# Weighted edge aggregation onto nodes, projection, residual add and layer normalisation

A Trainium2 kernel in raw Bass, and a series of changes to it. Each change is traced through the code, then its result is given.

The kernel sums weighted source rows and edge attributes per destination node, projects the sums, adds them to the centred `x` and normalises each row. The first `UNITS` units of 2048 edges are gathered: Pool issues one indirect DMA per tile into four `rows` slots, TensorE sums them by one-hot matrices, and VectorE adds the resulting windows into `sums`. The other edges go in groups of at most 18 tiles: VectorE builds one-hots, TensorE counts them into `count_ps`, ScalarE copies the counts out, and `sum_x` multiplies them with the resident `x_tab`. A step handles one group and one or two units, while edge indices are prepared and transposed in batches of four units ahead of use. Semaphores such as `gathered`, `counted`, `added` and `batch_turned` order the engines, and a chunk-wise branch handles inputs that are not narrow.

## The inputs

The reference program's inputs, by name, type and shape:

~~~text
x: float32 [12500, 64]
src: int32 [400000]
dst: int32 [400000]
edge_attr_64: float32 [400000, 64]
edge_weight1: float32 [400000, 1]
L0_gnn_node_w: float32 [64, 64]
L0_gnn_review_w: float32 [64, 64]
~~~

## The kernel

This version passes the check below. Parts that the changes do not touch are left out, as marked.

~~~python
from collections import namedtuple
from contextlib import ExitStack
import concourse.bass as bass
from concourse import mybir
ALU = mybir.AluOpType
ACT = mybir.ActivationFunctionType
F32 = mybir.dt.float32
F16 = mybir.dt.float16
BF16 = mybir.dt.bfloat16
I32 = mybir.dt.int32
U32 = mybir.dt.uint32
AX_X = mybir.AxisListType.X
P = 128
LO_BITS = 7
TILES = 25
CHUNK_SLOTS = 2
PARTS = 5
PART_BUFS = 3
WIN = 128
WIN_SHIFT = 7
GT = 18
HOT_BUFS = 3
SPAN = 7
UT = 16
SLOTS = 4
BATCH = 4
CYCLE = 16
UNITS = 116
STEPS = (2, 1, 2, 1, 2, 2, 1, 2, 1, 2)
LATE_UNITS = 4
QUARTERS = 4
LEAD = 8
AT_FIRST = 0.09
AT_TILE = 0.034
PAD = 32
BEGUN = 2
FAR = -1000.0
LN_EPS = 1e-5
def build(nc, x, src, dst, attr, weight, node_w, review_w, out):
    NODES, F = x.shape
    EDGES = src.shape[0]
    CHUNK = P * TILES
    ALL_CHUNKS = EDGES // CHUNK
    GROUP = GT * P
    UNIT = UT * P
    COUNTED_FROM = UNITS * UNIT
    COUNTED = (EDGES - COUNTED_FROM) // P
    GROUPS = (COUNTED - 1) // GT + 1
    GT0 = COUNTED - (GROUPS - 1) * GT
    PER_PART = TILES // PARTS
    NS = GT * SPAN
    HI = (NODES - 1) // P + 1
    HALF = HI * SPAN // 2
    ROUND_GROUPS = len(STEPS)
    ROUNDS = (GROUPS - 1) // ROUND_GROUPS - 1
    BT = BATCH * UT
    BATCHES = UNITS // BATCH
    QUADS = P // PAD
    BLOCKS_U = UT // QUADS
# ... lines 60 to 65 left out
    MAX_WINDOWS = (NODES - 1) // WIN + 1
    ALL_WINDOWS = MAX_WINDOWS * ALL_CHUNKS
    late_rows = range(((UNITS - LATE_UNITS) * UNIT * NODES // EDGES - WIN) // P,
                      (UNITS * UNIT * NODES // EDGES + 2 * WIN) // P + 1)
    LATE_NODES = (late_rows[0] * P, (late_rows[-1] + 1) * P)
    J = 8
# ... lines 72 to 74 left out
    BLOCKS = len(blocks)
    late = [b for b, (h, _) in enumerate(blocks) if h in late_rows]
    early = [b for b in range(BLOCKS) if b not in late]
    ACT_BLOCKS = len(early) // 2 + 1
    assert late_rows[-1] + 1 < NODES // P and late_rows[0] > 0
    BY_P = NODES // P
    G_DST_DMAS = 1 + (GT - 1) // GT0 + 1
    with ExitStack() as ctx:
        def sb(name, shape, dt=F32):
            return ctx.enter_context(nc.sbuf_tensor(name, shape, dt))
        def ps(name, shape, dt=F32):
            return ctx.enter_context(nc.psum_tensor(name, shape, dt))
        def sem(name):
            return ctx.enter_context(nc.semaphore(name))
# ... lines 89 to 137 left out
        def part(at, np_, shape, dt=F32):
            size = 1
            for n in shape:
                size *= n
            flat = room[0:np_, at:at + size]
            flat = flat.bitcast(dt) if dt != F32 else flat
            return at + size, flat.rearrange("p (a b) -> p a b", a=shape[0])
# ... lines 145 to 197 left out
        REL_COL = (W0 + 1) * GT
# ... lines 199 to 269 left out
        def by_partition(dram, c):
            return dram[bass.ds(c * CHUNK, CHUNK)].rearrange("(p k) -> p k", k=TILES)
        def tiles_of(g):
            return GT0 if isinstance(g, int) and g == 0 else GT
        def edges_of(g):
            if isinstance(g, int) and g == 0:
                return bass.ds(COUNTED_FROM, GT0 * P)
            return bass.ds(COUNTED_FROM + GT0 * P + (g - 1) * GROUP, GROUP)
        def tiles_before(g):
            return 0 if isinstance(g, int) and g == 0 else (g - 1) * GT + GT0
        weights = weight.rearrange("e a -> (e a)")
        def is_narrow(eng):
            return eng.value_load(flag_tab[0:1, 0:1], min_val=0, max_val=1)
        def is_calm(eng):
            return eng.value_load(flag_tab[0:1, 1:2], min_val=0, max_val=1)
        Unit = namedtuple("Unit", "u i b r")
        Batch = namedtuple("Batch", "q buf stage k")
        Step = namedtuple("Step", "g units batch added")
        def unit_at(r, i):
            return Unit(r * CYCLE + i, i % CYCLE, r * BATCH + i // BATCH, r)
        def batch_at(r, c):
            return Batch(r * BATCH + c, c % BATCH, c % 2, r * (BATCH // 2) + c // 2)
        def round_steps(r):
            i, adds = 0, r * (CYCLE + ROUND_GROUPS) + 1
            for n, size in enumerate(STEPS):
                units = [unit_at(r, k) for k in range(i, i + size)]
                begun = [k // BATCH for k in range(i, i + size) if k % BATCH == 0]
                batch = batch_at(r, begun[0] + 2) if begun else None
                if isinstance(r, int) and batch and batch.q >= BATCHES:
                    batch = None
                yield Step(r * ROUND_GROUPS + n + 1, units, batch, adds)
                i += size
                adds += size + 1
        last_units = [unit_at(ROUNDS + 1, i) for i in range(LATE_UNITS)]
        last_adds = (ROUNDS + 1) * (CYCLE + ROUND_GROUPS) + 1
        def each_unit(eng, do):
            with eng.Fori(0, ROUNDS + 1) as r:
                for i in range(CYCLE):
                    do(unit_at(r, i))
            for unit in last_units:
                do(unit)
        def at_chunk_slot(c):
            return c, c % CHUNK_SLOTS, c // CHUNK_SLOTS
        def each_chunk(eng, do):
            with eng.Fori(0, ALL_CHUNKS // CHUNK_SLOTS) as r:
                for s in range(CHUNK_SLOTS):
                    do(r * CHUNK_SLOTS + s, s, r)
            assert ALL_CHUNKS % CHUNK_SLOTS == 1
            return do(*at_chunk_slot(ALL_CHUNKS - 1))
        @block.sync
        def _(sp):
            def load_batch(batch):
                if not isinstance(batch.q, int) or batch.q >= 2:
                    sp.wait_ge(batch_turned, batch.q - 1)
                edges = bass.ds(batch.q * (BT * P), BT * P)
                for n, dram in enumerate((src, dst)):
# ... lines 326 to 329 left out
            def load_attr(unit):
                s = unit.i % SLOTS
                if not isinstance(unit.u, int) or unit.u >= SLOTS:
                    sp.wait_ge(unit_summed, unit.u - SLOTS + 1 + BEGUN)
                sp.dma_start(rows[:, s, :, F:2 * F],
                             attr[bass.ds(unit.u * UNIT, UNIT), :].rearrange("(t e) f -> e t f", e=P)
                             ).then_inc(attr_landed[s], 16)
            def load_unit(unit):
                if unit.i % BATCH == 0:
                    c = unit.i // BATCH
                    batch = Batch(unit.b + 1, (c + 1) % BATCH, (c + 1) % 2, None)
                    if not isinstance(unit.b, int) or 2 <= batch.q < BATCHES:
                        load_batch(batch)
                load_attr(unit)
            def load_chunk(c, s, r):
                sp.wait_ge(slot_free[s], r + 1)
                sp.dma_start(src_sb[:, s, :], by_partition(src, c)).then_inc(src_landed[s], 16)
                sp.dma_start(dst_sb[:, s, :], by_partition(dst, c)).then_inc(edge_landed[s], 16)
                sp.dma_start(w_sb[:, s, :], by_partition(weights, c)).then_inc(edge_landed[s], 16)
                sp.dma_start(chunk_rows[:, s, :, F:2 * F],
                             attr[bass.ds(c * CHUNK, CHUNK), :].rearrange("(p k) f -> p k f", k=TILES)
                             ).then_inc(edge_landed[s], 16)
            for c in range(2):
                load_batch(batch_at(0, c))
            sp.dma_start(u_dst, dst[0:COUNTED_FROM].rearrange("(u t e) -> u t e", t=UT, e=P)).then_inc(u_dst_loaded, 16)
            sp.dma_start(g_dst[1:GROUPS, :, :], dst[COUNTED_FROM + GT0 * P:EDGES].rearrange(
                "(g t e) -> g t e", t=GT, e=P)).then_inc(g_dst_loaded, 16)
# ... lines 357 to 373 left out
            with sp.Else():
                for s in range(SLOTS):
                    sp.wait_ge(attr_landed[s], 16)
                    sp.wait_ge(gathered[s], 16 * UT)
                sp.dma_start(dst_i[:, 0, :], dst.rearrange("(c e) -> c e", e=CHUNK)).then_inc(chunk_dst_loaded, 16)
                each_chunk(sp, load_chunk)
# ... lines 380 to 385 left out
                whole = min(j, BY_P - h0)
                if whole:
                    sp.dma_start(out[h0 * P:(h0 + whole) * P, :].rearrange("(h l) f -> l h f", l=P),
                                 x_tab[:, h0:h0 + whole, :]).then_inc(stored, 16)
                if whole < j:
                    sp.dma_start(out[BY_P * P:NODES, :], x_tab[0:NODES - BY_P * P, BY_P, :]).then_inc(stored, 16)
            sp.wait_ge(stored, 16 * (sum(h0 < BY_P for h0, _ in blocks) + (BY_P < HI)))
        @block.gpsimd
        def _(pool):
            def wait_progress(unit, quarter):
                steps_ahead, at = divmod(((unit.i * QUARTERS + quarter - LEAD) * ROUND_GROUPS) / (CYCLE * QUARTERS), 1)
                g = unit.r * ROUND_GROUPS + int(steps_ahead) + 1
                if isinstance(g, int) and (g < 1 or g >= GROUPS):
                    return
                t = int((at - AT_FIRST) / AT_TILE)
                if at < AT_FIRST:
                    pool.wait_ge(x_summed, g)
                elif t < GT:
                    pool.wait_ge(counted, tiles_before(g) + t + 1)
                elif not isinstance(g, int) or g + 1 < GROUPS:
                    pool.wait_ge(turned, g + 2)
            def gather_unit(unit):
                s, c = unit.i % SLOTS, unit.i // BATCH
                pool.wait_ge(src_ready, unit.b + 1)
                if not isinstance(unit.u, int) or unit.u >= SLOTS:
                    pool.wait_ge(unit_summed, unit.u - SLOTS + 1 + BEGUN)
                for t in range(UT):
                    if t % (UT // QUARTERS) == 0:
                        wait_progress(unit, t // (UT // QUARTERS))
                        pool.sem_inc(gathers_begun, 1)
                    k = unit.i % BATCH * UT + t
                    pool.indirect_dma_start(
                        out=rows[:, s, t, 0:F], out_offset=None, in_=x,
                        in_offset=bass.IndirectOffsetOnAxis(ap=src_cols[:, c, k:k + 1].bitcast(U32), axis=0),
                    ).then_inc(gathered[s], 16)
            def gather_chunk(c, s, r):
                pool.wait_ge(src_landed[s], (r + 1) * 16)
                pool.wait_ge(slot_free[s], r + 1)
                pool.sem_inc(gathers_begun, 1)
                for k in range(TILES):
                    pool.indirect_dma_start(
# ... lines 427 to 479 left out
            with pool.Else():
                for s in range(SLOTS):
                    pool.wait_ge(attr_landed[s], 16)
                    pool.wait_ge(gathered[s], 16 * UT)
                each_chunk(pool, gather_chunk)
            for n, b in enumerate((early + late)[ACT_BLOCKS:]):
# ... lines 486 to 491 left out
        def _(dve):
            steps = 0
            def step(ins):
                nonlocal steps
                steps += 1
                ins.then_inc(dve_step, 1)
                dve.wait_ge(dve_step, steps)
            def prepare_batch(batch):
                dve.wait_ge(batch_landed[batch.stage], (batch.k + 1) * 48)
                if not isinstance(batch.q, int) or batch.q >= 1:
                    dve.wait_ge(batch_turned, batch.q)
                src_i, dst_i = stage[batch.stage][:, 0, :], stage[batch.stage][:, 1, :]
                dve.tensor_reduce(unit_first[:, :], dst_i, AX_X, ALU.min).then_inc(batch_step, 1)
                dve.tensor_copy(unit_src[:, :], src_i)
                dve.wait_ge(batch_step, batch.q + 1)
                dve.tensor_scalar(unit_rel[:, :], dst_i, unit_first[:, 0:1], None, ALU.subtract)
                dve.tensor_scalar(first_at[:, :, :], first_mask[:, :, :], unit_first[:, 0:1], None, ALU.mult
                                  ).then_inc(batch_prepared, 1)
            def take_src(batch):
                dve.wait_ge(batch_read, batch.q + 1)
                dve.tensor_copy(src_cols[:, batch.buf, :], batch_ps[:, 0:BT]).then_inc(src_ready, 1)
            def make_unit_hot(unit):
                h, k = unit.i % 2, unit.i % BATCH * UT
                dve.wait_ge(batch_read, unit.b + 1)
                dve.wait_ge(unit_summed, unit.u - 1 + BEGUN)
                hot = unit_hot[h][:, :, 0:SPAN]
                rel, w = (rel_cols[:, unit.i // BATCH, n, k:k + UT].unsqueeze(2).to_broadcast([P, UT, SPAN])
                          for n in range(2))
                dve.tensor_tensor(hot, column[:, 0:SPAN].unsqueeze(1).to_broadcast([P, UT, SPAN]), rel, ALU.is_equal
                                  ).then_inc(unit_hot_made, 1)
                dve.wait_ge(unit_hot_made, unit.u * 2 + 1)
                dve.tensor_tensor(hot, hot, w, ALU.mult).then_inc(unit_hot_made, 1)
            def make_slot_hot(unit):
                k = unit.i % BATCH * BLOCKS_U
                dve.wait_ge(batch_read, unit.b + 1)
                dve.wait_ge(unit_multiplied, unit.u - 1 + BEGUN)
                dve.tensor_tensor(slot_hot[unit.i % 2][:, :, :],
                                  column[:, :].unsqueeze(1).to_broadcast([P, BLOCKS_U, WIN]),
                                  slot_dst[:, unit.i // BATCH, k:k + BLOCKS_U].unsqueeze(2).to_broadcast(
                                      [P, BLOCKS_U, WIN]), ALU.is_equal).then_inc(slot_hot_made, 1)
            def copy_unit(unit):
                dve.wait_ge(unit_summed, unit.u + 1 + BEGUN)
                dve.tensor_copy(unit_slots[unit.i % 2][:, :], unit_ps[:, :]).then_inc(unit_copied, 1)
            def add_unit(unit, before):
                base = dve.value_load(unit_tab[0:1, bass.ds(unit.u, 1)], min_val=0, max_val=NODES - 1)
                dve.wait_ge(added, before)
                dve.wait_ge(unit_multiplied, unit.u + 1 + BEGUN)
                dve.tensor_tensor(sums[:, bass.ds(base, WIN)], sums[:, bass.ds(base, WIN)], unit_window_ps, ALU.add
                                  ).then_inc(added, 1)
            def add_chunk(c, s, r, first=None):
                base = dve.value_load(base_tab[0:1, 0, bass.ds(c, 1)], min_val=0, max_val=NODES - 1)
                if first is None:
                    first = dve.value_load(window_tab[0:1, 0, bass.ds(c, 1)], min_val=0, max_val=ALL_WINDOWS)
                until = dve.value_load(window_tab[0:1, 0, bass.ds(c + 1, 1)], min_val=0, max_val=ALL_WINDOWS)
                dve.wait_ge(edge_landed[s], (r + 1) * 48)
                dve.wait_ge(left_ready, first + c + 1)
                dve.tensor_scalar(dst_left[:, 0, :], dst_sb[:, s, :], lo_all[:, 0, bass.ds(c, 1)], None, ALU.subtract
                                  ).then_inc(left_ready, 1)
                with dve.Fori(first, until) as w:
                    dve.wait_ge(left_ready, w + c + 2)
                    for q in range(PARTS):
                        if q >= PART_BUFS:
                            dve.wait_ge(part_used[q - PART_BUFS], w + 1)
                        for i in range(PER_PART):
                            k = q * PER_PART + i
                            made = dve.tensor_scalar(scatter[:, q % PART_BUFS, i * WIN:(i + 1) * WIN], column[:, :],
                                                     dst_left[:, 0, k:k + 1], w_sb[:, s, k:k + 1],
                                                     ALU.is_equal, ALU.mult)
                        made.then_inc(scatter_ready[q], 1)
                    dve.wait_ge(window_summed, w + 1)
                    dve.wait_ge(window_added, w + 1)
                    dve.tensor_scalar(dst_left[:, 0, :], dst_left[:, 0, :], float(WIN), None, ALU.subtract
                                      ).then_inc(left_ready, 1)
                    to = nc.s_assert_within(
                        base + (w - first) * WIN, 0, NODES - 1, skip_runtime_bounds_check_because=
                        "a chunk's last window begins at or before its largest dst, which is a node")
                    dve.tensor_tensor(sums[:, bass.ds(to, WIN)], sums[:, bass.ds(to, WIN)],
                                      window_ps[:, 0:WIN], ALU.add).then_inc(window_added, 1)
                dve.sem_inc(slot_free[s], 1)
                return until
# ... lines 572 to 594 left out
            def prepare(g):
                nt = tiles_of(g)
                dve.wait_ge(g_rows_landed, (g + 1) * 48)
                if not (isinstance(g, int) and g == 0):
                    dve.wait_ge(turned, g)
                src_i, dst_i, w_i = g_idx[0:nt, 0, :], g_idx[0:nt, 1, :], g_w[0:nt, :]
                cut, pack, parts = w_cut[0:nt, :, :], packed[0:nt, :, :], hi_lo[0:nt, :, :]
                dve.tensor_reduce(tile_first[0:nt, :], dst_i, AX_X, ALU.min).then_inc(prep_step, 1)
                dve.tensor_scalar(parts[:, 0, :], src_i, LO_BITS, None, ALU.arith_shift_right)
                dve.tensor_scalar(parts[:, 1, :], src_i, P - 1, None, ALU.bitwise_and)
                dve.tensor_copy(cut[:, 0, :], w_i).then_inc(prep_step, 1)
                dve.wait_ge(prep_step, 5 * g + 2)
                dve.tensor_scalar(pack[:, REL, :], dst_i, tile_first[0:nt, 0:1], None, ALU.subtract)
                dve.tensor_tensor(pack[:, W1, :], w_i, cut[:, 0, :], ALU.subtract).then_inc(prep_step, 1)
                dve.wait_ge(prep_step, 5 * g + 3)
                dve.tensor_copy(cut[:, 1, :], pack[:, W1, :]).then_inc(prep_step, 1)
                dve.scalar_tensor_tensor(pack[:, KEY, :], parts[:, 0, :], float(SPAN), pack[:, REL, :],
                                         ALU.mult, ALU.add)
                dve.tensor_copy(pack[:, LO, :], parts[:, 1, :]).then_inc(prep_step, 1)
                dve.wait_ge(prep_step, 5 * g + 5)
                dve.tensor_tensor(pack[:, W2, :], pack[:, W1, :], cut[:, 1, :], ALU.subtract
                                  ).then_inc(prepared, 1)
            def make_hot(g, tiles):
                n0 = tiles_before(g)
                for t in tiles:
                    h = t % HOT_BUFS
                    if t >= HOT_BUFS:
                        dve.wait_ge(counted, n0 + t - HOT_BUFS + 1)
                    dve.tensor_scalar(hot_key[h][:, :], count16[:, :], cols[:, KEY, t:t + 1], None, ALU.is_equal)
                    made = dve.scalar_tensor_tensor(
                        hot_lo[h][:, :, :], count16[:, 0:P].unsqueeze(1).to_broadcast([P, 3, P]), cols[:, LO, t:t + 1],
                        cols[:, W1:W0 + 1, t].unsqueeze(2).to_broadcast([P, 3, P]), ALU.is_equal, ALU.mult)
                    made.then_inc(hot_ready, 1)
            def begin_hot(g):
                dve.wait_ge(cols_ready, g + 1)
                n0, nt = tiles_before(g), tiles_of(g)
                if not (isinstance(g, int) and g == 0):
                    dve.wait_ge(counted, n0)
                rel = hot_rel[:, 0:nt, :]
                dve.tensor_tensor(rel, column[:, 0:SPAN].unsqueeze(1).to_broadcast([P, nt, SPAN]),
                                  cols[:, REL, 0:nt].unsqueeze(2).to_broadcast([P, nt, SPAN]), ALU.is_equal
                                  ).then_inc(hot_rel_ready, 1)
                dve.wait_ge(hot_rel_ready, g * 2 + 1)
                dve.tensor_tensor(rel, rel, cols[:, W0, 0:nt].unsqueeze(2).to_broadcast([P, nt, SPAN]), ALU.mult
                                  ).then_inc(hot_rel_ready, 1)
                make_hot(g, range(HOT_BUFS))
            def make_slots_hot(g):
                dve.wait_ge(cols_ready, g + 1)
                dve.tensor_scalar(slot_scatter[:, :], column[0:NS, :], slot_rel[:, 0:1], None, ALU.is_equal
                                  ).then_inc(slots_hot, 1)
            def add_slots(g, before):
                base = dve.value_load(group_tab[0:1, bass.ds(g, 1)], min_val=0, max_val=NODES - 1)
                dve.wait_ge(added, before)
                dve.wait_ge(slots_multiplied, g + 1)
                dve.tensor_tensor(sums[:, bass.ds(base, WIN)], sums[:, bass.ds(base, WIN)],
                                  slot_window_ps, ALU.add).then_inc(added, 1)
            def total_nodes():
                dve.wait_ge(x_tab_loaded, 32 if NODES % P else 16)
                for h0, j in blocks:
                    made = dve.tensor_reduce(x_total[:, h0:h0 + j], x_tab[:, h0:h0 + j, :], AX_X, ALU.add)
                made.then_inc(totals_ready, 1)
                dve.wait_ge(totals_ready, 1)
            def centre(b):
                h0, j = blocks[b]
                y = x_tab[:, h0:h0 + j, :]
                dve.scalar_tensor_tensor(y, x_total[:, h0:h0 + j].unsqueeze(2).to_broadcast([P, j, F]), -1.0 / F, y,
                                         ALU.mult, ALU.add).then_inc(centred, 1)
            def finish(which, before):
                centre(which[0])
                for n in range(len(which) + 2):
                    if n < len(which):
                        h0, j = blocks[which[n]]
                        y = x_tab[:, h0:h0 + j, :]
                        dve.wait_ge(centred, before + n + 1)
                        dve.wait_ge(out_multiplied, before + n + 1)
                        dve.tensor_tensor(y, y, out_ps[(before + n) % 2][:, 0:j, 0:F], ALU.add).then_inc(out_added, 1)
                    if n + 1 < len(which):
                        centre(which[n + 1])
                    if 1 <= n <= len(which):
                        h0, j = blocks[which[n - 1]]
                        dve.wait_ge(squared, before + n)
                        dve.tensor_reduce(var[:, h0:h0 + j], square[:, (before + n - 1) % 2, 0:j, :], AX_X, ALU.add
                                          ).then_inc(var_ready, 1)
                    if n >= 2:
                        h0, j = blocks[which[n - 2]]
                        dve.wait_ge(std_ready, before + n - 1)
                        dve.reciprocal(rstd[:, h0:h0 + j], std[:, h0:h0 + j]).then_inc(rstd_ready, 1)
            def sums_are_ready(adds):
                dve.wait_ge(added, adds)
                dve.sem_inc(sums_ready, 1)
            dve.wait_ge(masks_made, 6)
# ... lines 686 to 737 left out
            made.then_inc(col_ready, 1)
            dve.memset(sums[:, :], 0.0).then_inc(added, 1)
            dve.wait_ge(rows_turned, 1)
            at_ = GROUPS + UNITS
# ... lines 742 to 763 left out
            with dve.If(narrow == 1):
# ... lines 765 to 771 left out
                def step_of(at, ahead):
                    g, units = at.g, at.units
                    make_slot_hot(units[0])
                    make_hot(g, range(HOT_BUFS, 2 * HOT_BUFS))
                    for unit in units[1:]:
                        make_unit_hot(unit)
                    make_hot(g, range(2 * HOT_BUFS, 3 * HOT_BUFS))
                    for unit in units[1:]:
                        make_slot_hot(unit)
                    make_hot(g, range(3 * HOT_BUFS, 4 * HOT_BUFS))
                    add_unit(units[0], at.added)
                    make_hot(g, range(4 * HOT_BUFS, GT))
                    for unit in units[1:]:
                        add_unit(unit, at.added + 1)
                    for unit in ahead:
                        make_unit_hot(unit)
                    if at.batch:
                        prepare_batch(at.batch)
                    add_slots(g - 1, at.added + len(units))
                    make_slots_hot(g)
                    if not (isinstance(g, int) and g == GROUPS - 1):
                        prepare(g + 1)
                        if at.batch:
                            take_src(at.batch)
                        begin_hot(g + 1)
                def run_steps(r, after):
                    steps_ = list(round_steps(r))
                    for at, next_ in zip(steps_, [*(s.units for s in steps_[1:]), after]):
                        step_of(at, next_[0:1])
                with dve.Fori(0, ROUNDS) as r:
                    run_steps(r, [unit_at(r + 1, 0)])
                run_steps(ROUNDS, last_units)
                total_nodes()
                add_slots(GROUPS - 1, last_adds)
                make_slot_hot(last_units[0])
                make_unit_hot(last_units[1])
                make_slot_hot(last_units[1])
                dve.wait_ge(x_summed, GROUPS)
                calm_now = is_calm(dve)
                with dve.If(calm_now == 1):
                    sums_are_ready(last_adds + 1)
                    finish(early, 0)
# ... lines 814 to 835 left out
        def _(act):
            def load_rows(g):
                nt = tiles_of(g)
                for dram, to in ((src, g_idx[0:nt, 0, :]), (dst, g_idx[0:nt, 1, :]), (weights, g_w[0:nt, :])):
                    act.dma_start(to, dram[edges_of(g)].rearrange("(t e) -> t e", e=P)).then_inc(g_rows_landed, 16)
            def load_attr(g):
                act.dma_start(g_attr[:, 0:tiles_of(g), :], attr[edges_of(g), :].rearrange("(t e) f -> e t f", e=P)
                              ).then_inc(g_attr_landed, 16)
            def read_batch(batch):
                act.wait_ge(batch_turned, batch.q + 1)
                act.activation(slot_dst[:, batch.buf, :], first_ps, ACT.Identity, bias=part_f[:, 1:2])
                act.activation(rel_cols[:, batch.buf, :, :].rearrange("p n t -> p (n t)"), batch_ps[:, BT:3 * BT],
                               ACT.Copy).then_inc(batch_read, 1)
            def copy_unit(unit):
                act.wait_ge(unit_summed, unit.u + 1 + BEGUN)
                act.wait_ge(unit_multiplied, unit.u - 1 + BEGUN)
                act.activation(unit_slots[unit.i % 2][:, :], unit_ps[:, :], ACT.Copy).then_inc(unit_copied, 1)
            def read_cols(g):
                act.wait_ge(turned, g + 1)
                if not isinstance(g, int) or g >= 1:
                    act.wait_ge(slots_hot, g)
# ... lines 857 to 861 left out
            def read_slots(g):
                act.wait_ge(slots_turned, g + 1)
                act.activation(slot_rows[:, :], slot_rows_ps, ACT.Copy).then_inc(slots_read, 1)
            def read_counts(g, tiles):
                n0 = tiles_before(g)
                for t in tiles:
                    act.wait_ge(counted, n0 + t + 1)
                    if t == 0 and not (isinstance(g, int) and g == 0):
                        act.wait_ge(x_summed, g)
                    act.activation(
                        counts[:, :, t * SPAN:(t + 1) * SPAN].rearrange("p (a h) d -> p a h d", a=2),
                        count_ps[t % 2][:, :, 0:HALF].rearrange("p a (h d) -> p a h d", d=SPAN), ACT.Copy
                    ).then_inc(counts_read, 1)
            def read_attr(g):
                for odd in range(2):
                    half = slice(odd * F, (odd + 1) * F)
                    tiles = slice(odd, tiles_of(g), 2)
                    last = act.activation(attr_sums[half, :].rearrange("p (t d) -> p t d", d=SPAN)[:, tiles, :],
                                          attr_ps[half, 0:NS].rearrange("p (t d) -> p t d", d=SPAN)[:, tiles, :],
                                          ACT.Copy)
                last.then_inc(attr_read, 1)
            def read_x_sums(g):
                act.wait_ge(x_summed, g + 1)
                ns = tiles_of(g) * SPAN
                act.activation(x_sums[:, 0:ns], x_sums_ps[:, 0:ns], ACT.Copy).then_inc(x_read, 1)
# ... lines 887 to 899 left out
            with act.If(is_narrow(act) == 1):
# ... lines 901 to 907 left out
                read_x_sums(0)
                def step_of(at):
                    g, units = at.g, at.units
                    copy_unit(units[0])
                    read_slots(g - 1)
                    read_counts(g, range(0, 2 * HOT_BUFS))
                    for unit in units[1:]:
                        copy_unit(unit)
                    read_counts(g, range(2 * HOT_BUFS, GT))
                    read_attr(g)
                    if not (isinstance(g, int) and g == GROUPS - 1):
                        load_attr(g + 1)
                        if at.batch:
                            read_batch(at.batch)
                        read_cols(g + 1)
                        if not (isinstance(g, int) and g == GROUPS - 2):
                            load_rows(g + 2)
                    read_x_sums(g)
# ... lines 926 to 951 left out
        def _(pe):
            def turn_batch(batch):
                pe.wait_ge(batch_prepared, batch.q + 1)
                if not isinstance(batch.q, int) or batch.q >= 1:
                    pe.wait_ge(batch_read, batch.q)
                    pe.wait_ge(src_ready, batch.q)
                pe.matmul(first_ps, quad_of[:, :], first_at[:, 0, :], start=True, stop=False)
                pe.matmul(first_ps, all_ones[:, :], first_at[:, 1, :], start=False, stop=True)
                for n, from_ in enumerate((unit_src, unit_rel, stage_w[batch.stage])):
                    done = pe.transpose(batch_ps[:, n * BT:(n + 1) * BT], from_[:, :], ident[0:BT, 0:BT])
                done.then_inc(batch_turned, 1)
            def sum_unit(unit):
                s, h = unit.i % SLOTS, unit.i % 2
                pe.wait_ge(unit_hot_made, unit.u * 2 + 2)
                pe.wait_ge(attr_landed[s], (unit.b + 1) * 16)
                pe.wait_ge(gathered[s], (unit.b + 1) * (16 * UT))
                pe.wait_ge(unit_copied, unit.u + BEGUN)
                for b in range(BLOCKS_U):
                    for j in range(QUADS):
                        t = b * QUADS + j
                        done = pe.matmul(unit_ps[j * PAD:(j + 1) * PAD, b * 2 * F:(b + 1) * 2 * F],
                                         unit_hot[h][:, t, :], rows[:, s, t, :], start=True, stop=True)
                done.then_inc(unit_summed, 1)
            def multiply_unit(unit, before):
                pe.wait_ge(unit_copied, unit.u + 1 + BEGUN)
                pe.wait_ge(slot_hot_made, unit.u + 1)
                pe.wait_ge(added, before)
                for b in range(BLOCKS_U):
                    done = pe.matmul(unit_window_ps, unit_slots[unit.i % 2][:, b * 2 * F:(b + 1) * 2 * F],
                                     slot_hot[unit.i % 2][:, b, :], start=(b == 0), stop=(b == BLOCKS_U - 1))
                done.then_inc(unit_multiplied, 1)
            def sum_chunk(c, s, r, first=None):
                if first is None:
                    first = pe.value_load(window_tab[0:1, 0, bass.ds(c, 1)], min_val=0, max_val=ALL_WINDOWS)
                until = pe.value_load(window_tab[0:1, 0, bass.ds(c + 1, 1)], min_val=0, max_val=ALL_WINDOWS)
                with pe.Fori(first, until) as w:
                    pe.wait_ge(edge_landed[s], (r + 1) * 48)
                    pe.wait_ge(window_added, w + 1)
# ... lines 990 to 1001 left out
            def turn_cols(g):
                pe.wait_ge(prepared, g + 1)
                if not isinstance(g, int) or g >= 1:
                    pe.wait_ge(cols_ready, g)
                nt = tiles_of(g)
                pe.matmul(turn_ps[0:nt * SPAN, REL_COL:REL_COL + 1], spread[0:nt, 0:nt * SPAN], tile_first[0:nt, 0:1],
                          start=True, stop=True)
                for q in range(W0):
                    pe.transpose(turn_ps[:, q * GT:q * GT + nt], packed[0:nt, q, :], ident[0:nt, 0:nt])
                pe.transpose(turn_ps[:, W0 * GT:W0 * GT + nt], g_w[0:nt, :], ident[0:nt, 0:nt]).then_inc(turned, 1)
            def count_tiles(g, tiles):
                n0 = tiles_before(g)
                for t in tiles:
                    h, b = t % HOT_BUFS, t % 2
                    pe.wait_ge(hot_ready, n0 + t + 1)
                    if t % 2 == 0:
                        until = min(t + 2, tiles_of(g))
                        pe.matmul(attr_ps[0:(until - t) * F, t * SPAN:until * SPAN],
                                  g_attr[:, t:until, :].rearrange("p t f -> p (t f)"),
                                  hot_rel[:, t:until, :].rearrange("p t d -> p (t d)"), start=True, stop=True)
                    if not (isinstance(g, int) and n0 + t < 2):
                        pe.wait_ge(counts_read, n0 + t - 1)
                    for i in range(3):
                        for a in range(2):
                            last = pe.matmul(count_ps[b][:, a, 0:HALF], hot_lo[h][:, i, :],
                                             hot_key[h][:, a * HALF:(a + 1) * HALF], start=(i == 0), stop=(i == 2))
                    last.then_inc(counted, 1)
            def wait_attr(g):
                pe.wait_ge(g_attr_landed, (g + 1) * 16)
                if not isinstance(g, int) or g >= 1:
                    pe.wait_ge(attr_read, g)
            def sum_x(g, batch=None):
                ns = tiles_of(g) * SPAN
                pe.wait_ge(counts_read, tiles_before(g) + tiles_of(g))
                if not isinstance(g, int) or g >= 1:
                    pe.wait_ge(slots_read, g)
                for hi in range(HI):
                    if hi == HI // 2:
                        if batch:
                            pe.wait_ge(attr_read, g + 1)
                            turn_batch(batch)
                        if not (isinstance(g, int) and g == GROUPS - 1):
                            turn_cols(g + 1)
                    half = hi % 2
                    done = pe.matmul(x_sums_ps[half * F:(half + 1) * F, 0:ns], x_tab[:, hi, :], counts[:, hi, 0:ns],
                                     start=(hi < 2), stop=(hi >= HI - 2))
                done.then_inc(x_summed, 1)
            def turn_slots(g):
                pe.wait_ge(x_read, g + 1)
                pe.wait_ge(attr_read, g + 1)
                pe.matmul(slot_rows_ps[:, 0:F], x_sums[:, :], fold[:, :], start=True, stop=True)
                pe.matmul(slot_rows_ps[:, F:2 * F], attr_sums[:, :], fold[:, :], start=True, stop=True
                          ).then_inc(slots_turned, 1)
            def multiply_slots(g, before):
                pe.wait_ge(added, before)
                pe.wait_ge(slots_read, g + 1)
                pe.wait_ge(slots_hot, g + 1)
                pe.matmul(slot_window_ps, slot_rows[:, :], slot_scatter[:, :], start=True, stop=True
                          ).then_inc(slots_multiplied, 1)
            def multiply_out(which, before, ready):
                pe.wait_ge(sums_ready, ready)
                for n, b in enumerate(which, before):
                    h0, j = blocks[b]
                    if n >= 2:
                        pe.wait_ge(out_added, n - 1)
                    for i in range(j):
                        last = pe.matmul(out_ps[n % 2][:, i, :], sums[:, (h0 + i) * P:(h0 + i + 1) * P], w_t[:, :],
                                         start=True, stop=True)
                    last.then_inc(out_multiplied, 1)
# ... lines 1071 to 1077 left out
            at_ = 0
            for col, n in ((g_bad[:, 0, 7:8], GROUPS), (u_bad[:, 0, 7:8], UNITS), (g_lo_hi[:, 0, 0:1], GROUPS),
                           (u_lo_hi[:, 0, 0:1], UNITS), (u_last[:, 0, :], UNITS)):
                turned_row = pe.matmul(row_ps[0:1, at_:at_ + n], col, ident[0:n, 0:n], start=True, stop=True)
                at_ += n
            turned_row.then_inc(rows_turned, 1)
            pe.wait_ge(w_loaded, 32)
            pe.transpose(w_t_ps[:, 0:F], w_both[:, :], ident[0:F, 0:F]).then_inc(w_turned, 1)
            pe.wait_ge(w_t_ready, 1)
            pe.wait_ge(tables_ready, 1)
            with pe.If(is_narrow(pe) == 1):
                turn_cols(0)
                wait_attr(0)
                pe.wait_ge(src_ready, 2)
                count_tiles(0, range(GT0))
                pe.wait_ge(x_tab_loaded, 32 if NODES % P else 16)
                sum_x(0)
                def step_of(at, turned_batch):
                    g, units = at.g, at.units
                    sum_unit(units[0])
                    turn_slots(g - 1)
                    wait_attr(g)
                    if turned_batch:
                        pe.wait_ge(src_ready, turned_batch.q + 1)
                    for n, from_ in enumerate(range(0, GT, 2 * HOT_BUFS)):
                        count_tiles(g, range(from_, min(GT, from_ + 2 * HOT_BUFS)))
                        if n < len(units):
                            multiply_unit(units[n], at.added + n)
                        if n + 1 < len(units):
                            sum_unit(units[n + 1])
                    multiply_slots(g - 1, at.added + len(units))
                    sum_x(g, at.batch)
                def run_steps(r):
                    batch = None
                    for at in round_steps(r):
                        step_of(at, batch)
                        batch = at.batch
                with pe.Fori(0, ROUNDS) as r:
                    run_steps(r)
                run_steps(ROUNDS)
                turn_slots(GROUPS - 1)
                multiply_slots(GROUPS - 1, last_adds)
                calm_now = is_calm(pe)
                with pe.If(calm_now == 1):
                    multiply_out(early, 0, 1)
                for n, unit in enumerate(last_units):
                    sum_unit(unit)
                    if n:
                        multiply_unit(last_units[n - 1], last_adds + n)
                multiply_unit(last_units[-1], last_adds + LATE_UNITS)
                with pe.If(calm_now == 0):
                    multiply_out(early, 0, 2)
            with pe.Else():
                pe.wait_ge(x_tab_loaded, 32 if NODES % P else 16)
                pe.wait_ge(g_attr_landed, 16)
# ... lines 1133 to 1142 left out
INPUTS = ["x", "src", "dst", "edge_attr_64", "edge_weight1", "L0_gnn_node_w", "L0_gnn_review_w"]
def kernel(**inputs):
# ... lines 1145 to 1149 left out
    for name in INPUTS:
        a = np.ascontiguousarray(inputs[name])
        arrays[name] = a
        args.append(nc.dram_tensor(name, a.shape, mybir.dt.from_np(a.dtype), kind="ExternalInput").ap())
    out = nc.dram_tensor("out", arrays["x"].shape, F32, kind="ExternalOutput").ap()
# ... lines 1155 to 1158 left out
~~~

## The check

Each version is built for the chip and then run in the instruction-level simulator with its race detector on. The run must end, and the outputs must be finite and agree with the reference within bounds. A version can fail by a data race (a PSUM bank conflict among them), a semaphore race, a deadlock, NaN or inf, wrong values, a read of memory that it has not written, or a refusal by the build. The simulator fills memory that was never written with NaN and refuses most reads of bytes that still belong to an earlier tile.

## Change 1, to the kernel above

This one passes the check and is taken as given; some later changes start from it.

~~~diff
--- before.py
+++ after.py
@@ -409,10 +409,8 @@
                 pool.wait_ge(src_ready, unit.b + 1)
                 if not isinstance(unit.u, int) or unit.u >= SLOTS:
                     pool.wait_ge(unit_summed, unit.u - SLOTS + 1 + BEGUN)
+                pool.sem_inc(gathers_begun, 1)
                 for t in range(UT):
-                    if t % (UT // QUARTERS) == 0:
-                        wait_progress(unit, t // (UT // QUARTERS))
-                        pool.sem_inc(gathers_begun, 1)
                     k = unit.i % BATCH * UT + t
                     pool.indirect_dma_start(
                         out=rows[:, s, t, 0:F], out_offset=None, in_=x,
~~~

## Change 2, on top of change 1

~~~diff
--- before.py
+++ after.py
@@ -28,10 +28,6 @@
 UNITS = 116
 STEPS = (2, 1, 2, 1, 2, 2, 1, 2, 1, 2)
 LATE_UNITS = 4
-QUARTERS = 4
-LEAD = 8
-AT_FIRST = 0.09
-AT_TILE = 0.034
 PAD = 32
 BEGUN = 2
 FAR = -1000.0
@@ -282,11 +278,11 @@
             return eng.value_load(flag_tab[0:1, 0:1], min_val=0, max_val=1)
         def is_calm(eng):
             return eng.value_load(flag_tab[0:1, 1:2], min_val=0, max_val=1)
-        Unit = namedtuple("Unit", "u i b r")
+        Unit = namedtuple("Unit", "u i b")
         Batch = namedtuple("Batch", "q buf stage k")
         Step = namedtuple("Step", "g units batch added")
         def unit_at(r, i):
-            return Unit(r * CYCLE + i, i % CYCLE, r * BATCH + i // BATCH, r)
+            return Unit(r * CYCLE + i, i % CYCLE, r * BATCH + i // BATCH)
         def batch_at(r, c):
             return Batch(r * BATCH + c, c % BATCH, c % 2, r * (BATCH // 2) + c // 2)
         def round_steps(r):
@@ -392,18 +388,6 @@
             sp.wait_ge(stored, 16 * (sum(h0 < BY_P for h0, _ in blocks) + (BY_P < HI)))
         @block.gpsimd
         def _(pool):
-            def wait_progress(unit, quarter):
-                steps_ahead, at = divmod(((unit.i * QUARTERS + quarter - LEAD) * ROUND_GROUPS) / (CYCLE * QUARTERS), 1)
-                g = unit.r * ROUND_GROUPS + int(steps_ahead) + 1
-                if isinstance(g, int) and (g < 1 or g >= GROUPS):
-                    return
-                t = int((at - AT_FIRST) / AT_TILE)
-                if at < AT_FIRST:
-                    pool.wait_ge(x_summed, g)
-                elif t < GT:
-                    pool.wait_ge(counted, tiles_before(g) + t + 1)
-                elif not isinstance(g, int) or g + 1 < GROUPS:
-                    pool.wait_ge(turned, g + 2)
             def gather_unit(unit):
                 s, c = unit.i % SLOTS, unit.i // BATCH
                 pool.wait_ge(src_ready, unit.b + 1)
@@ -506,7 +490,7 @@
                 dve.tensor_scalar(first_at[:, :, :], first_mask[:, :, :], unit_first[:, 0:1], None, ALU.mult
                                   ).then_inc(batch_prepared, 1)
             def take_src(batch):
-                dve.wait_ge(batch_read, batch.q + 1)
+                dve.wait_ge(batch_turned, batch.q + 1)
                 dve.tensor_copy(src_cols[:, batch.buf, :], batch_ps[:, 0:BT]).then_inc(src_ready, 1)
             def make_unit_hot(unit):
                 h, k = unit.i % 2, unit.i % BATCH * UT
@@ -779,19 +763,19 @@
                     make_hot(g, range(3 * HOT_BUFS, 4 * HOT_BUFS))
                     add_unit(units[0], at.added)
                     make_hot(g, range(4 * HOT_BUFS, GT))
-                    for unit in units[1:]:
-                        add_unit(unit, at.added + 1)
                     for unit in ahead:
                         make_unit_hot(unit)
                     if at.batch:
                         prepare_batch(at.batch)
+                    for unit in units[1:]:
+                        add_unit(unit, at.added + 1)
                     add_slots(g - 1, at.added + len(units))
                     make_slots_hot(g)
                     if not (isinstance(g, int) and g == GROUPS - 1):
                         prepare(g + 1)
-                        if at.batch:
-                            take_src(at.batch)
                         begin_hot(g + 1)
+                    if at.batch:
+                        take_src(at.batch)
                 def run_steps(r, after):
                     steps_ = list(round_steps(r))
                     for at, next_ in zip(steps_, [*(s.units for s in steps_[1:]), after]):
@@ -1036,7 +1020,6 @@
                 for hi in range(HI):
                     if hi == HI // 2:
                         if batch:
-                            pe.wait_ge(attr_read, g + 1)
                             turn_batch(batch)
                         if not (isinstance(g, int) and g == GROUPS - 1):
                             turn_cols(g + 1)
@@ -1050,8 +1033,7 @@
                 pe.matmul(slot_rows_ps[:, 0:F], x_sums[:, :], fold[:, :], start=True, stop=True)
                 pe.matmul(slot_rows_ps[:, F:2 * F], attr_sums[:, :], fold[:, :], start=True, stop=True
                           ).then_inc(slots_turned, 1)
-            def multiply_slots(g, before):
-                pe.wait_ge(added, before)
+            def multiply_slots(g):
                 pe.wait_ge(slots_read, g + 1)
                 pe.wait_ge(slots_hot, g + 1)
                 pe.matmul(slot_window_ps, slot_rows[:, :], slot_scatter[:, :], start=True, stop=True
@@ -1086,35 +1068,29 @@
             with pe.If(is_narrow(pe) == 1):
                 turn_cols(0)
                 wait_attr(0)
-                pe.wait_ge(src_ready, 2)
                 count_tiles(0, range(GT0))
                 pe.wait_ge(x_tab_loaded, 32 if NODES % P else 16)
                 sum_x(0)
-                def step_of(at, turned_batch):
+                def step_of(at):
                     g, units = at.g, at.units
                     sum_unit(units[0])
                     turn_slots(g - 1)
                     wait_attr(g)
-                    if turned_batch:
-                        pe.wait_ge(src_ready, turned_batch.q + 1)
                     for n, from_ in enumerate(range(0, GT, 2 * HOT_BUFS)):
                         count_tiles(g, range(from_, min(GT, from_ + 2 * HOT_BUFS)))
                         if n < len(units):
                             multiply_unit(units[n], at.added + n)
                         if n + 1 < len(units):
                             sum_unit(units[n + 1])
-                    multiply_slots(g - 1, at.added + len(units))
+                    multiply_slots(g - 1)
                     sum_x(g, at.batch)
-                def run_steps(r):
-                    batch = None
+                with pe.Fori(0, ROUNDS) as r:
                     for at in round_steps(r):
-                        step_of(at, batch)
-                        batch = at.batch
-                with pe.Fori(0, ROUNDS) as r:
-                    run_steps(r)
-                run_steps(ROUNDS)
+                        step_of(at)
+                for at in round_steps(ROUNDS):
+                    step_of(at)
                 turn_slots(GROUPS - 1)
-                multiply_slots(GROUPS - 1, last_adds)
+                multiply_slots(GROUPS - 1)
                 calm_now = is_calm(pe)
                 with pe.If(calm_now == 1):
                     multiply_out(early, 0, 1)
~~~

The change deletes `wait_progress`, moves `take_src` and the later `add_unit` calls, lets `take_src` wait on `batch_turned`, and drops several tensor-engine waits. Two things are to be checked: whether accesses by different engines to the PSUM banks of `batch_ps`, `first_ps` and `attr_ps` stay ordered, and whether `multiply_slots`, without its `added` wait, writes `slot_window_ps` only when no vector-engine read of that bank can be running.

`turn_batch` adds one to `batch_turned` per batch. `read_batch` on ScalarE waits for `batch.q + 1`, then reads `first_ps` and `batch_ps[:, BT:3 * BT]`. `take_src` on VectorE now waits for that same count and reads `batch_ps[:, 0:BT]`. The deleted `attr_read` and `src_ready` waits paired `attr_ps` with these buffers, as one shared bank requires; 126 + 192 + 16 columns fit its 512.

Batches 0 and 1 precede the steps, since `batch_at(r, begun[0] + 2)` starts at 2. For batch 0 one increment releases both engines, and nothing in either function orders their reads. The Trainium skill's PSUM page counts reads against reads as collisions, so this is a race.

`slot_window_ps` keeps its order behind `add_slots(g - 2)`, which precedes `make_slots_hot(g - 1)`; `slots_hot` is still awaited. It loses its order behind `add_unit(units[1])`, and `turn_batch` loses its order behind `read_attr`. Both gaps open in step 1, whose `sum_unit` already needs `src_ready` and `batch_read` at 1, so batch 0 is met first.

Verdict: it fails with a data race.

Result: the version failed with a data race.

~~~text
PsumBankConflict: PSUM bank conflict (core 0): Activation READ(attr_ps) and the earlier DVE READ(attr_ps) both use PSUM bank 6, partitions 0-31, and nothing orders them: the earlier instruction is DVE instruction #20 and engine Activation is only synchronized with DVE instructions through #19. Two engines may not access one 2048-byte PSUM bank within the same 32-partition quadrant at the same time, reads included and whether or not their bytes overlap (here partitions 0-127 on DVE and 0-127 on Activation): the bank is one single-ported RAM per partition and the hardware does not arbitrate. On trn2 the NEFF runs to completion and NRT reports TRAINIUM_NC_ERROR_TYPE_PSUM_COLLISION (NRT_EXEC_COMPLETED_WITH_ERR, code 1004), a colliding read can return corrupted data and a colliding Activation or DVE write is mostly dropped; measured for every pairing of a PE write, an Activation read or write and a DVE read or write in one block, clean across quadrants and across banks. Order the two with a semaphore wait, or put them on different banks. (neuron-cc's scheduler fences such pairs, in a pass concourse does not run; Tile serializes the accesses to each PSUM bank.)
[cut]
~~~

## Change 3, to the kernel above

~~~diff
--- before.py
+++ after.py
@@ -25,8 +25,8 @@
 SLOTS = 4
 BATCH = 4
 CYCLE = 16
-UNITS = 116
-STEPS = (2, 1, 2, 1, 2, 2, 1, 2, 1, 2)
+UNITS = 100
+STEPS = (1, 1, 1, 1, 1, 1, 2, 1, 1, 1, 1, 1, 1, 2)
 LATE_UNITS = 4
 QUARTERS = 4
 LEAD = 8
~~~

The change lowers `UNITS` from 116 to 100 and replaces the ten-entry `STEPS` with a fourteen-entry one, so more edges go through the counted groups. Two things are to be checked: whether the derived `GROUPS`, `GT0`, `ROUNDS` and `BATCHES` make the rounds cover every group, unit and batch exactly once, and whether `wait_progress` only awaits progress that does not depend on the gather it holds back.

Both `STEPS` sum to 16. The passing kernel's 116 units are 7 * 16 + 4, so `ROUNDS` is 6 and `GROUPS` 71; the only multiple of `CHUNK` = 3200 giving this is 400000 edges. With 100 units, `COUNTED` is 1525, `GROUPS` 85, `GT0` 13 and `ROUNDS` 84 // 14 - 1 = 5. Six rounds cover groups 1 to 84 and units 0 to 95; group 0 and four late units complete them. Units 0, 4, 8 and 12 begin separate steps, so batches 2 to 24 are handed out once, and 25 is dropped by `batch.q >= BATCHES`.

`wait_progress` picks step index floor((4i + quarter - 8) * 14 / 64), below 0.875i - 1.09 or equal. The tightest units are 7 and 15: 5.03 against use in index 6, and 12.03 against 13. The awaited step therefore always precedes the using step and needs only earlier units' gathers, which Pool issued before. Late unit 96 awaits `turned` at 85, the total, made in `sum_x(83)`. Unit 97's last quarter fails `g + 1 < GROUPS`, and units 98 and 99 return at `g >= GROUPS`. No circle closes.

Verdict: it passes the check.

Result: the version passed the check.

## Change 4, on top of change 1

~~~diff
--- before.py
+++ after.py
@@ -28,10 +28,6 @@
 UNITS = 116
 STEPS = (2, 1, 2, 1, 2, 2, 1, 2, 1, 2)
 LATE_UNITS = 4
-QUARTERS = 4
-LEAD = 8
-AT_FIRST = 0.09
-AT_TILE = 0.034
 PAD = 32
 BEGUN = 2
 FAR = -1000.0
@@ -282,11 +278,11 @@
             return eng.value_load(flag_tab[0:1, 0:1], min_val=0, max_val=1)
         def is_calm(eng):
             return eng.value_load(flag_tab[0:1, 1:2], min_val=0, max_val=1)
-        Unit = namedtuple("Unit", "u i b r")
+        Unit = namedtuple("Unit", "u i b")
         Batch = namedtuple("Batch", "q buf stage k")
         Step = namedtuple("Step", "g units batch added")
         def unit_at(r, i):
-            return Unit(r * CYCLE + i, i % CYCLE, r * BATCH + i // BATCH, r)
+            return Unit(r * CYCLE + i, i % CYCLE, r * BATCH + i // BATCH)
         def batch_at(r, c):
             return Batch(r * BATCH + c, c % BATCH, c % 2, r * (BATCH // 2) + c // 2)
         def round_steps(r):
@@ -392,18 +388,6 @@
             sp.wait_ge(stored, 16 * (sum(h0 < BY_P for h0, _ in blocks) + (BY_P < HI)))
         @block.gpsimd
         def _(pool):
-            def wait_progress(unit, quarter):
-                steps_ahead, at = divmod(((unit.i * QUARTERS + quarter - LEAD) * ROUND_GROUPS) / (CYCLE * QUARTERS), 1)
-                g = unit.r * ROUND_GROUPS + int(steps_ahead) + 1
-                if isinstance(g, int) and (g < 1 or g >= GROUPS):
-                    return
-                t = int((at - AT_FIRST) / AT_TILE)
-                if at < AT_FIRST:
-                    pool.wait_ge(x_summed, g)
-                elif t < GT:
-                    pool.wait_ge(counted, tiles_before(g) + t + 1)
-                elif not isinstance(g, int) or g + 1 < GROUPS:
-                    pool.wait_ge(turned, g + 2)
             def gather_unit(unit):
                 s, c = unit.i % SLOTS, unit.i // BATCH
                 pool.wait_ge(src_ready, unit.b + 1)
@@ -971,7 +955,7 @@
                                          unit_hot[h][:, t, :], rows[:, s, t, :], start=True, stop=True)
                 done.then_inc(unit_summed, 1)
             def multiply_unit(unit, before):
-                pe.wait_ge(unit_copied, unit.u + 1 + BEGUN)
+                pe.wait_ge(unit_copied, unit.u + 1)
                 pe.wait_ge(slot_hot_made, unit.u + 1)
                 pe.wait_ge(added, before)
                 for b in range(BLOCKS_U):
@@ -1036,7 +1020,6 @@
                 for hi in range(HI):
                     if hi == HI // 2:
                         if batch:
-                            pe.wait_ge(attr_read, g + 1)
                             turn_batch(batch)
                         if not (isinstance(g, int) and g == GROUPS - 1):
                             turn_cols(g + 1)
~~~

The change deletes the unused `wait_progress` and its constants, lowers the `unit_copied` threshold in `multiply_unit` by `BEGUN`, and removes the `attr_read` wait before `turn_batch`. Two things are to be checked: whether `multiply_unit` reads `unit_slots` only after that unit's `copy_unit` has finished, and whether `turn_batch` writes `first_ps` and `batch_ps` only when no read of `attr_ps` can conflict with it.

ScalarE runs `copy_unit(units[0])` ahead of `read_counts(g, range(0, 2 * HOT_BUFS))`, and `count_tiles` for tile 5 waits for `counts_read` at `n0 + 4`. ScalarE is strict FIFO, so `multiply_unit(units[0], ...)` follows the copy. For `units[1]`, tile 11 waits for `n0 + 10`, which lies past the second copy. Units 112 to 114 are covered by the next `sum_unit`. Unit 115 has no such cover, since its threshold is 116 and its `sum_unit` already passed 117, but its wait for `added` at `last_adds + 4` needs `add_unit` of unit 114, which VectorE issues after its copy of unit 115. That point comes after all the steps.

`read_attr(g)` follows the last `read_counts` on ScalarE. `sum_x(g, batch)` waits for those counts and for `slots_read` at g, which ScalarE raises before them. `turn_batch` then waits for `batch_prepared` and for the previous batch's `batch_read` and `src_ready`; none of them follows `read_attr(g)`.

`pe.wait_ge(src_ready, turned_batch.q + 1)` holds the `attr_ps` matmuls behind reads of `batch_ps`, an order that a shared bank requires. In step 1, with batch 2, the write of `first_ps` is thus unordered against the scalar read of `attr_ps`. On a chip `HI // 2` matmuls lie between, but only a semaphore would order them. This is a race.

Verdict: it fails with a data race.

Result: the version failed with a data race.

~~~text
PsumBankConflict: PSUM bank conflict (core 0): PE WRITE(attr_ps) and the earlier Activation READ(attr_ps) both use PSUM bank 6, partitions 0-31, and nothing orders them: the earlier instruction is Activation instruction #55 and engine PE is only synchronized with Activation instructions through #54. Two engines may not access one 2048-byte PSUM bank within the same 32-partition quadrant at the same time, reads included and whether or not their bytes overlap (here partitions 0-63 on Activation and 0-127 on PE): the bank is one single-ported RAM per partition and the hardware does not arbitrate. On trn2 the NEFF runs to completion and NRT reports TRAINIUM_NC_ERROR_TYPE_PSUM_COLLISION (NRT_EXEC_COMPLETED_WITH_ERR, code 1004), a colliding read can return corrupted data and a colliding Activation or DVE write is mostly dropped; measured for every pairing of a PE write, an Activation read or write and a DVE read or write in one block, clean across quadrants and across banks. Order the two with a semaphore wait, or put them on different banks. (neuron-cc's scheduler fences such pairs, in a pass concourse does not run; Tile serializes the accesses to each PSUM bank.)
[cut]
~~~

## Change 5, on top of change 1

~~~diff
--- before.py
+++ after.py
@@ -28,10 +28,6 @@
 UNITS = 116
 STEPS = (2, 1, 2, 1, 2, 2, 1, 2, 1, 2)
 LATE_UNITS = 4
-QUARTERS = 4
-LEAD = 8
-AT_FIRST = 0.09
-AT_TILE = 0.034
 PAD = 32
 BEGUN = 2
 FAR = -1000.0
@@ -282,11 +278,11 @@
             return eng.value_load(flag_tab[0:1, 0:1], min_val=0, max_val=1)
         def is_calm(eng):
             return eng.value_load(flag_tab[0:1, 1:2], min_val=0, max_val=1)
-        Unit = namedtuple("Unit", "u i b r")
+        Unit = namedtuple("Unit", "u i b")
         Batch = namedtuple("Batch", "q buf stage k")
         Step = namedtuple("Step", "g units batch added")
         def unit_at(r, i):
-            return Unit(r * CYCLE + i, i % CYCLE, r * BATCH + i // BATCH, r)
+            return Unit(r * CYCLE + i, i % CYCLE, r * BATCH + i // BATCH)
         def batch_at(r, c):
             return Batch(r * BATCH + c, c % BATCH, c % 2, r * (BATCH // 2) + c // 2)
         def round_steps(r):
@@ -392,18 +388,6 @@
             sp.wait_ge(stored, 16 * (sum(h0 < BY_P for h0, _ in blocks) + (BY_P < HI)))
         @block.gpsimd
         def _(pool):
-            def wait_progress(unit, quarter):
-                steps_ahead, at = divmod(((unit.i * QUARTERS + quarter - LEAD) * ROUND_GROUPS) / (CYCLE * QUARTERS), 1)
-                g = unit.r * ROUND_GROUPS + int(steps_ahead) + 1
-                if isinstance(g, int) and (g < 1 or g >= GROUPS):
-                    return
-                t = int((at - AT_FIRST) / AT_TILE)
-                if at < AT_FIRST:
-                    pool.wait_ge(x_summed, g)
-                elif t < GT:
-                    pool.wait_ge(counted, tiles_before(g) + t + 1)
-                elif not isinstance(g, int) or g + 1 < GROUPS:
-                    pool.wait_ge(turned, g + 2)
             def gather_unit(unit):
                 s, c = unit.i % SLOTS, unit.i // BATCH
                 pool.wait_ge(src_ready, unit.b + 1)
@@ -533,7 +517,7 @@
             def add_unit(unit, before):
                 base = dve.value_load(unit_tab[0:1, bass.ds(unit.u, 1)], min_val=0, max_val=NODES - 1)
                 dve.wait_ge(added, before)
-                dve.wait_ge(unit_multiplied, unit.u + 1 + BEGUN)
+                dve.wait_ge(unit_multiplied, unit.u + 1)
                 dve.tensor_tensor(sums[:, bass.ds(base, WIN)], sums[:, bass.ds(base, WIN)], unit_window_ps, ALU.add
                                   ).then_inc(added, 1)
             def add_chunk(c, s, r, first=None):
@@ -779,19 +763,19 @@
                     make_hot(g, range(3 * HOT_BUFS, 4 * HOT_BUFS))
                     add_unit(units[0], at.added)
                     make_hot(g, range(4 * HOT_BUFS, GT))
-                    for unit in units[1:]:
-                        add_unit(unit, at.added + 1)
                     for unit in ahead:
                         make_unit_hot(unit)
                     if at.batch:
                         prepare_batch(at.batch)
+                    for unit in units[1:]:
+                        add_unit(unit, at.added + 1)
                     add_slots(g - 1, at.added + len(units))
                     make_slots_hot(g)
                     if not (isinstance(g, int) and g == GROUPS - 1):
                         prepare(g + 1)
-                        if at.batch:
-                            take_src(at.batch)
                         begin_hot(g + 1)
+                    if at.batch:
+                        take_src(at.batch)
                 def run_steps(r, after):
                     steps_ = list(round_steps(r))
                     for at, next_ in zip(steps_, [*(s.units for s in steps_[1:]), after]):
~~~

The change deletes the unused `wait_progress` and its constants, lowers the `unit_multiplied` threshold in `add_unit` by `BEGUN`, and moves the later `add_unit` calls after `prepare_batch` and `take_src` after `begin_hot`. Two things are to be checked: whether the new vector-engine order leaves no cycle of waits with the other engines, and whether `add_unit` reads `unit_window_ps` only after that unit's `multiply_unit` has completed.

The moved `add_unit(units[1])` now follows `make_unit_hot` and `prepare_batch`. The former, for unit u, needs unit u - 2 summed; the latter needs the previous batch turned, in an earlier step. Neither needs the delayed add, which TensorE first awaits in `multiply_slots`. `begin_hot(g + 1)` and `take_src` depend on turnings in `sum_x(g)`, while TensorE first awaits the new `src_ready` in step g + 1. No circle closes.

`unit_multiplied` starts at `BEGUN` = 2, since one multiply must satisfy the old threshold of 3 for unit 0. Waiting for `unit.u + 1` is thus met two units early. Inside a step `make_hot` still helps: tile 11 waits for tile 8 counted, tile 17 for tile 14, and these counts follow the two `multiply_unit` calls, because matmuls complete in program order.

Late units have no counts. Unit 112 asks for 113, while 2 + 112 = 114 stands before its `multiply_unit` begins; `added` at `last_adds + 1` is VectorE's own. The vector read of `unit_window_ps` is unordered against the four matmuls writing it: a bank race.

Verdict: it fails with a data race.

Result: the version failed with a data race.

~~~text
PsumBankConflict: PSUM bank conflict (core 0): DVE READ(turn_ps) and the earlier PE WRITE(turn_ps) both use PSUM bank 7, partitions 0-31, and nothing orders them: the earlier instruction is PE instruction #18436 and engine DVE is only synchronized with PE instructions through #18432. Two engines may not access one 2048-byte PSUM bank within the same 32-partition quadrant at the same time, reads included and whether or not their bytes overlap (here partitions 0-127 on PE and 0-127 on DVE): the bank is one single-ported RAM per partition and the hardware does not arbitrate. On trn2 the NEFF runs to completion and NRT reports TRAINIUM_NC_ERROR_TYPE_PSUM_COLLISION (NRT_EXEC_COMPLETED_WITH_ERR, code 1004), a colliding read can return corrupted data and a colliding Activation or DVE write is mostly dropped; measured for every pairing of a PE write, an Activation read or write and a DVE read or write in one block, clean across quadrants and across banks. Order the two with a semaphore wait, or put them on different banks. (neuron-cc's scheduler fences such pairs, in a pass concourse does not run; Tile serializes the accesses to each PSUM bank.)
[cut]
~~~
